# Spectral-gated image block followed by a top-2 routed expert layer

A Trainium2 kernel in raw Bass, and a series of changes to it. Each change is traced through the code, then its result is given.

The front end normalises tokens, gates feature maps and adds the result to the tokens; a router then sorts 4096 slots into 39 tiles of 128 rows. Two matmul tables over `hot` and `pay` give each tile its row indices and its gates. In the expert loop the sync queue loads fp32 weight quarters into four staging slots, the Scalar engine writes the fp16 high part and the Vector engine the low part into `wt`. The tensor engine's `step(n)` multiplies tile n by the first weights into `h_ps` and tile n - 2 by the second into `y_ps`, while Pool gathers input rows and adds output rows. Hand-placed semaphores such as `lo_done`, `xT_done`, `h_done` and `table_mm` order the engines.

## The inputs

The reference program's inputs, by name, type and shape:

~~~text
x: float32 [8, 256, 16, 16]
L0_conv_w1: float32 [8, 8]
L0_conv_b1: float32 [8]
L0_conv_gn_gamma: float32 [8]
L0_conv_gn_beta: float32 [8]
L0_conv_w_dw: float32 [8, 1, 3, 3]
L0_conv_b_dw: float32 [8]
L0_conv_w_pw: float32 [8, 8]
L0_conv_b_pw: float32 [8]
L0_conv_w_fp: float32 [8, 8]
L0_conv_b_fp: float32 [8]
L0_ffn_Wg: float32 [256, 8]
L0_ffn_W1: float32 [8, 256, 1024]
L0_ffn_b1: float32 [8, 1024]
L0_ffn_W2: float32 [8, 1024, 256]
L0_ffn_b2: float32 [8, 256]
~~~

## The kernel

This version passes the check below. Parts that the changes do not touch are left out, as marked.

~~~python
from contextlib import ExitStack
import numpy as np
import concourse.bass as bass
from concourse import mybir
ALU = mybir.AluOpType
ACT = mybir.ActivationFunctionType
AX_X = mybir.AxisListType.X
F32 = mybir.dt.float32
F16 = mybir.dt.float16
I32 = mybir.dt.int32
U32 = mybir.dt.uint32
U8 = mybir.dt.uint8
P = 128
B, C, H, W = 8, 256, 16, 16
PX = H * W
NTOK = B * PX
NBLK = NTOK // P
CG = 8
HALVES = C // P
NT = B * HALVES
PAD = H + 2
KW = W // 2 + 1
NF = H * KW
NMIX = 2 * NF + H + W
TAPS = 3
E, F, TOP_K = 8, 1024, 2
DC, FC = C // P, F // P
SLOTS_MOST = NTOK * TOP_K
TILES = SLOTS_MOST // P + E - 1
TCOL = TILES + 1
TROWS = NTOK + P
EPS_C, EPS_G = 1e-6, 1e-5
XS, WS, HS, GS = 64.0, 256.0, 16.0, 16384.0
LOW = -3e38
PIECE = DC * F
EXPERT = 4 * PIECE
EARLY = 4
FIRST = SLOTS_MOST // P // E
QUARTERS = 4
NQ = E * QUARTERS
QF = F * DC // 2
NSTG = 4
QUARTERS_FIRST = QUARTERS
QUARTERS_AHEAD = QUARTERS + 1
UNROLL = 4
LEAD = 3
NBIAS = 4
SCALES_BEHIND = 5
MULTIPLES = 1.5 * P * 2 ** 23
DVE_GATES = 12
POOL_PADS = 6
TINY = 1e-30
def _columns(widths):
    at, out = 0, {}
    for name, n in widths:
        out[name] = slice(at, at + n)
        at += n
    return out, at
CONST, NCONST = _columns([("ident", P), ("blocks", P), ("resize", H), ("own", CG),
                          ("tiles", TCOL), ("before", E * E), ("steps", NBLK), ("token", NBLK), ("rev", E),
                          ("spare", 1), ("minusrow", 1), ("spread", P), ("dft", DC * NMIX)])
C16, NC16 = _columns([("ident", P), ("earlier", P), ("ones", P), ("bias", P), ("iota", P), ("tiles", TCOL)])
PAR, NPAR = _columns([("w1", CG), ("wpw", CG), ("wdw", 9), ("b1", 1), ("gamma", 1), ("beta", 1),
                      ("bdw", 1), ("bpw", 1), ("bfp", 1), ("betarow", CG), ("wfp", CG * CG),
                      ("bpwrow", P), ("wg", HALVES * E), ("b1e", E * FC)])
def build(nc, x_tok, const, const16, params, w1, w2, b2, out):
    with ExitStack() as ctx:
        def sb(name, shape, dt=F32):
            return ctx.enter_context(nc.sbuf_tensor(name, shape, dt))
        def sem(name):
            return ctx.enter_context(nc.semaphore(name))
        xn_rows = nc.dram_tensor("xn_rows", [TROWS, C], F32, kind="Internal").ap()
        wbytes = sb("wt", [P, 2 * (E * EXPERT + NSTG * 2 * QF)], U8)
        wt = wbytes[:, :].bitcast(F16)
        late = wt[:, EARLY * EXPERT:].bitcast(F32)
# ... lines 76 to 90 left out
        cst = sb("cst", [P, NCONST])
        c16 = sb("c16", [P, NC16], F16)
        par = sb("par", [P, NPAR])
        b2t = sb("b2t", [P, NBIAS, C])
        b1t = sb("b1t", [P, NBIAS, FC])
        perm = sb("perm", [P, E], U32)
        def view(at, n, dt=F32):
            v = fb[:, at:at + n]
            return v if dt is F32 else v.bitcast(dt)
        tapw = view(1024, TAPS * 96).rearrange("p (k m) -> p k m", m=96)
        coefw = view(1312, 4 * P).rearrange("p (t m) -> p t m", m=P)
        shifted = [view(at, 512) for at in (1824, 2336, 0, 512)]
        rf = view(2848, 2 * 512).rearrange("p (s n) -> p s n", s=2)
        xc = rf
        sq = view(3872, 2 * 2 * NF).rearrange("p (s n) -> p s n", s=2)
        sig = view(4448, 2 * PX).rearrange("p (s n) -> p s n", s=2)
        def place(n, at, size):
            return wt[:, n * EXPERT + at:n * EXPERT + at + size]
        hot = place(1, 0, 2 * NBLK * P).rearrange("p (q r) -> p q r", r=P)
        xn = place(2, 0, EXPERT).bitcast(F32).rearrange("p (k n) -> p k n", n=C)
        eq = view(1152, NBLK * E).rearrange("p (k e) -> p k e", e=E)
        rest = view(1280, NBLK * E).rearrange("p (k e) -> p k e", e=E)
        pay = late[:, 0:2560].bitcast(F16).rearrange("p (q v i) -> p q v i", v=4, i=TCOL)
        xg = view(0, UNROLL * C).rearrange("p (s n) -> p s n", s=UNROLL)
        xT = view(1024, 512, F16).rearrange("p (s n) -> p s n", s=2)
        hid = view(1536, 2 * F).rearrange("p (s n) -> p s n", s=2)
        hhi = view(3584, F, F16).rearrange("p (s n) -> p s n", s=2)
        hlo = view(4608, F, F16).rearrange("p (s n) -> p s n", s=2)
        yb = view(5632, 2 * C).rearrange("p (s n) -> p s n", s=2)
        bn6 = sb("bn6", [P, NBLK, 6])
        mv = sb("mv", [P, NBLK, 2])
# ... lines 122 to 171 left out
        ps = ctx.enter_context(nc.psum_tensor("ps", [P, 8, 512], F32))
        QB, WB = [6, 7], [0, 1]
        xT_ps = ps[:, 0, 0:256]
        def h_ps(s):
            return ps[:, 1 + 2 * s:3 + 2 * s, :].rearrange("p b n -> p (b n)")
        def y_ps(s):
            return ps[:, 5 + s, :]
# ... lines 179 to 234 left out
        pay_done = sem("pay_done")
        hot_done = sem("hot_done")
        table_mm = sem("table_mm")
        table_done = sem("table_done")
# ... lines 239 to 245 left out
        hhi_done = sem("hhi_done")
        h_done = sem("h_done")
        ylo_done = sem("ylo_done")
        l2_mm = sem("l2_mm")
        y_done = sem("y_done")
        def quarter(h, part):
            at, q = h // QUARTERS * EXPERT, h % QUARTERS
            if q < DC:
                return wt[:, at + part * PIECE + q * F:at + part * PIECE + (q + 1) * F]
            at += 2 * PIECE + (q - DC) * 2 * QF
            return wt[:, at:at + 2 * QF].rearrange("p (f v d) -> p f v d", v=2, d=C)[:, :, part, :]
        def quarters_at(n):
            first = QUARTERS_FIRST if n == 0 else n + QUARTERS_AHEAD
            return range(first, min(n + QUARTERS_AHEAD + 1, NQ))
        def slot_of(u):
            return u if u < 4 else u % 2
        def staged(h):
            piece = stg[:, h % NSTG, :]
            return piece if h % QUARTERS < DC else piece.rearrange("p (f d) -> p f d", d=C)
        w1_dram = w1.rearrange("e (c p) f -> e p c f", p=P)
        w2_dram = w2.rearrange("e (c p) d -> e p c d", p=P)
        out_rows = out[0:NTOK, :].rearrange("(k p) c -> p k c", p=P)
        xn_dram = xn_rows[0:NTOK, :].rearrange("(k p) c -> p k c", p=P)
        x_dram = x_tok.rearrange("(k p) c -> p k c", p=P)
        col = lambda name, k=0: par[:, PAR[name].start + k:PAR[name].start + k + 1]
        cc = lambda name: cst[:, CONST[name]]
# ... lines 272 to 274 left out
        def _(sp):
            sp.dma_start(x_t := xt[:, 0:4, :], x_dram[:, 0:4, :]).then_inc(x_in[0], 16)
            sp.dma_start(par[:, :], params).then_inc(const_in, 16)
            sp.dma_start(cst[:, :], const).then_inc(const_in, 16)
            sp.dma_start(c16[:, :], const16).then_inc(const_in, 16)
            for q in range(1, 4):
                sp.dma_start(xt[:, 4 * q:4 * q + 4, :], x_dram[:, 4 * q:4 * q + 4, :]).then_inc(x_in[q], 16)
            sp.wait_ge(spare_zero, 1)
            sp.dma_start(xn_rows[NTOK:TROWS, :], zrow).then_inc(spare_set, 16)
            sp.dma_start(out[NTOK:TROWS, :], zrow).then_inc(spare_set, 16)
            place, expert = sp.alloc_register("place"), sp.alloc_register("expert")
            def load(h):
                if h % QUARTERS == 0:
                    sp.reg_load(expert, perm[0:1, h // QUARTERS:h // QUARTERS + 1].bitcast(I32))
                e = sp.snap(expert, min_val=0, max_val=E - 1)
                if h >= NSTG:
                    sp.wait_ge(lo_done, h - NSTG + 1)
                q = h % QUARTERS
                if q < DC:
                    src = w1_dram[bass.ds(e, 1), :, q, :].rearrange("e p f -> (e p) f")
                else:
                    n = FC // 2
                    src = w2_dram[bass.ds(e, 1), :, (q - DC) * n:(q - DC + 1) * n, :].rearrange("e p c d -> (e p) c d")
                sp.dma_start(staged(h), src).then_inc(stg_in[h % NSTG], 16)
            tile_place, tile_expert = sp.alloc_register("tile_place"), sp.alloc_register("tile_expert")
            def biases(i):
                sp.reg_load(tile_place, texp[0:1, i:i + 1])
                at = sp.snap(tile_place, min_val=0, max_val=E - 1)
                sp.reg_load(tile_expert, perm[0:1, bass.ds(at, 1)].bitcast(I32))
                e = sp.snap(tile_expert, min_val=0, max_val=E - 1)
                if i >= NBIAS:
                    sp.wait_ge(y_done, i - NBIAS + 1)
                sp.dma_start(b1t[:, i % NBIAS, :], params[:, bass.ds(e * FC + PAR["b1e"].start, FC)])\
                    .then_inc(bias_in[i % NBIAS], 16)
                sp.dma_start(b2t[:, i % NBIAS, :], b2[0:1, bass.ds(e * C, C)].broadcast_to([P, C]))\
                    .then_inc(bias_in[i % NBIAS], 16)
            def rows_out(b):
                sp.wait_ge(xn_done, 2 * b + 2)
                sp.dma_start(xn_dram[:, 2 * b:2 * b + 2, :], xn[:, 2 * b:2 * b + 2, :]).then_inc(xn_out, 16)
            for b in range(B):
                sp.wait_ge(t_done, b + 1)
                sp.dma_start(out_rows[:, 2 * b:2 * b + 2, :], xt[:, 2 * b:2 * b + 2, :]).then_inc(t_out, 16)
                if b == B - 2:
                    for early in range(B - 1):
                        rows_out(early)
            sp.wait_ge(perm_done, 1)
            for h in range(NSTG):
                load(h)
            rows_out(B - 1)
            sp.wait_ge(table_done, 2)
            for i in range(NBIAS):
                biases(i)
            for h in range(NSTG, quarters_at(0)[-1] + NSTG + 1):
                load(h)
            for n in range(1, TILES):
                if n + NBIAS - 1 < TILES:
                    biases(n + NBIAS - 1)
                for h in quarters_at(n):
                    if h + NSTG < NQ:
                        load(h + NSTG)
            sp.wait_ge(add_out, 16 * TILES)
        @block.gpsimd
        def _(pool):
            nc.gpsimd.memset(late[:, NBLK * C:NBLK * C + NT * PAD * PAD], 0.0).then_inc(pad_zero, 1)
            nc.gpsimd.memset(zrow, 0.0).then_inc(spare_zero, 1)
# ... lines 340 to 344 left out
            def scales(b):
                at = slice(2 * b, 2 * b + 2)
                pool.wait_ge(var_t, b + 1)
                g.tensor_scalar(shift64[:, at], tmv[:, at, 0], -1.0, None, ALU.mult)
                g.tensor_scalar(trs64[:, at], tmv[:, at, 1], EPS_G, 1.0 / XS ** 2, ALU.add, ALU.mult).then_inc(pool_step, 1)
                pool.wait_ge(pool_step, 2 * b + 1)
                g.tensor_tensor(out=trs64[:, at], in0=trs64[:, at], in1=minus_half[:, at], op=ALU.pow)\
                    .then_inc(pool_step, 1)
                pool.wait_ge(pool_step, 2 * b + 2)
                g.tensor_tensor(out=shift64[:, at], in0=shift64[:, at], in1=trs64[:, at], op=ALU.mult).then_inc(trs_done, 1)
# ... lines 355 to 390 left out
            def gather(i):
                g = i % UNROLL
                if i >= UNROLL:
                    pool.wait_ge(xT_mm, i - (UNROLL - 1))
                nc.gpsimd.indirect_dma_start(
                    out=xg[:, g, :], out_offset=None, in_=xn_rows,
                    in_offset=bass.IndirectOffsetOnAxis(ap=idx[:, i:i + 1].bitcast(U32), axis=0),
                ).then_inc(g_in[g], 16)
            def add(i):
                if i > 0:
                    pool.wait_ge(add_out, 16 * i)
                pool.wait_ge(y_done, i + 1)
                nc.gpsimd.indirect_dma_start(
                    out=out, out_offset=bass.IndirectOffsetOnAxis(ap=idx[:, i:i + 1].bitcast(U32), axis=0),
                    in_=yb[:, i % 2, :], in_offset=None, compute_op=ALU.add).then_inc(add_out, 16)
            for i in range(LEAD):
                gather(i)
# ... lines 408 to 413 left out
        def _(act):
            def split_hi(h):
                act.wait_ge(stg_in[h % NSTG], 16 * (h // NSTG + 1))
                nc.scalar.activation(quarter(h, 0), staged(h), ACT.Copy, scale=WS).then_inc(hi_done, 1)
            def deviation(dst, var, eps, done):
                nc.scalar.activation(dst, var, ACT.Sqrt, bias=eps[:, 0:1]).then_inc(done, 1)
# ... lines 420 to 442 left out
            def shift(u):
                act.wait_ge(taps_mm, u + 1)
                if u >= 4:
                    act.wait_ge(map_done, u - 3 if u < 6 else u - 1)
                for r in range(TAPS):
                    q = slice(32 * r, 32 * r + 32)
                    src, dst, n = max(r - 1, 0), max(1 - r, 0), H - abs(r - 1)
                    a = nc.scalar.activation(
                        shifted[slot_of(u)][q, :].rearrange("p (t h w) -> p t h w", t=2, w=W)[:, :, dst:dst + n, :],
                        ps[q, QB[u % 2], :].rearrange("p (t h w) -> p t h w", t=2, w=W)[:, :, src:src + n, :],
                        ACT.Copy)
                a.then_inc(shift_done, 1)
# ... lines 455 to 470 left out
            def sigmoids(u):
                act.wait_ge(map_done, u + 1)
                for t in (2 * u, 2 * u + 1):
                    if t == 0:
                        act.wait_ge(coef_done, 5)
                    if t >= 2:
                        act.wait_ge(z_done, t - 1)
                    nc.scalar.activation(sig[:, t % 2, :], ps[:, WB[u % 2], (t % 2) * PX:(t % 2 + 1) * PX],
                                         ACT.Sigmoid, bias=bias[:, t:t + 1]).then_inc(sig_done, 1)
            def rows(b):
                act.wait_ge(trs_done, b + 1)
                for k in (2 * b, 2 * b + 1):
                    nc.scalar.activation(xn[:, k, :], xt[:, k, :], ACT.Identity, bias=shift64[:, k:k + 1],
                                         scale=trs64[:, k:k + 1]).then_inc(xn_done, 1)
            def turned_hi(n):
                act.wait_ge(xT_mm, n + 1)
                if n >= 2:
                    act.wait_ge(l1_mm, n - 1)
                nc.scalar.activation(xT[:, n % 2, 0:C], xT_ps, ACT.Copy).then_inc(xThi_done, 1)
            for u in range(B):
                sigmoids(u)
                if u in (0, 1, 4, 5):
                    shift(u + 4 if u < 2 else u + 2)
                if u > SCALES_BEHIND:
                    rows(u - SCALES_BEHIND - 1)
            for b in range(B - SCALES_BEHIND - 1, B):
                rows(b)
            for h in range(QUARTERS_FIRST):
                split_hi(h)
            act.wait_ge(logit_done, 2)
            nc.scalar.activation(sgl[:, :, :], lg[:, :, :], ACT.Sigmoid, scale=1.0 / XS).then_inc(sigl_done, 1)
            nc.scalar.activation(scrap[:, :], eps_c, ACT.Gelu_apprx_tanh)
            turned_hi(0)
            for n in range(TILES):
                s = n % 2
                if n + 1 < TILES:
                    turned_hi(n + 1)
                for h in quarters_at(n):
                    if h == QUARTERS:
                        act.wait_ge(table_mm, 2)
                    split_hi(h)
                act.wait_ge(bias_in[n % NBIAS], 32 * (n // NBIAS + 1))
                act.wait_ge(l1_mm, n + 1)
                if n >= 2:
                    act.wait_ge(h_done, n - 1)
                for f in range(FC):
                    a = nc.scalar.activation(hid[:, s, f * P:(f + 1) * P], h_ps(s)[:, f * P:(f + 1) * P],
                                             ACT.Gelu_apprx_tanh, bias=b1t[:, n % NBIAS, f:f + 1],
                                             scale=1.0 / (XS * WS))
                a.then_inc(gelu_done, 1)
        @block.tensor
        def _(pe):
            ident = cc("ident")
            dft = cc("dft").rearrange("p (c n) -> p c n", c=DC)
            pe.wait_ge(const_in, 48)
            pe.wait_ge(small_ready, 1)
# ... lines 527 to 530 left out
            def x_logits(b):
                if b == 0:
                    pe.wait_ge(small_ready, 2)
                pe.wait_ge(tr_copied, b + 1)
                for k in range(2):
                    o = (2 * b + k) * E
                    for a in range(HALVES):
                        m = pe.matmul(ps[:, 7, o:o + E], xc[:, b % 2, a * PX + k * P:a * PX + (k + 1) * P],
                                      wgc[:, a, :], start=(b == 0 and k == 0 and a == 0), stop=(a == HALVES - 1),
                                      skip_group_check=True)
                if b == B - 1:
                    m.then_inc(x_logit_mm, 1)
# ... lines 543 to 563 left out
            pe.matmul(ps[:, 4, :], w1d[:, :], rc[:, :, :].rearrange("p t n -> p (t n)"),
                      start=True, stop=True).then_inc(gate_mm, 1)
            pe.wait_ge(tapw_done, 1)
            pe.wait_ge(padded, POOL_PADS)
            pe.wait_ge(tr_copied, B)
            def taps(u):
                if u >= 2:
                    pe.wait_ge(shift_done, u - 1)
                for k in range(TAPS):
                    m = pe.matmul(ps[0:96, QB[u % 2], :], tapw[:, k, :],
                                  xln_pad[:, 2 * u:2 * u + 2, 1:1 + H, k:k + W],
                                  start=(k == 0), stop=(k == TAPS - 1))
                m.then_inc(taps_mm, 1)
            def rest(u):
# ... lines 578 to 582 left out
                for t in (2 * u, 2 * u + 1):
                    pe.wait_ge(coef_done, t + 1 if t < 4 else t + 2)
                    pe.matmul(ps[:, WB[u % 2], (t % 2) * PX:(t % 2 + 1) * PX], coefw[:, t % 4, :], gated[:, t, :],
                              start=False, stop=False)
# ... lines 587 to 592 left out
            pe.matmul(ps[0:NT, 5, 128:256], ones_row[0:1, 0:NT],
                      par[0:1, PAR["bpwrow"]], start=False, stop=True).then_inc(small_mm, 1)
            for u in range(1, 4):
                taps(u)
# ... lines 597 to 599 left out
            pe.wait_ge(small_ready, 5)
            pe.matmul(ps[:, 5, 288:288 + NT], cc("blocks"), bterm[:, :], start=True, stop=True).then_inc(small_mm, 1)
            taps(5)
            def back(b):
# ... lines 604 to 613 left out
                for k in range(2):
                    o = (2 * b + k) * E
                    for a in range(HALVES):
                        m = pe.matmul(ps[:, 4, o:o + E], z[:, 2 * b + a, k * P:(k + 1) * P], wgc[:, a, :],
                                      start=(b == 0 and k == 0 and a == 0), stop=(a == HALVES - 1), skip_group_check=True)
                if b == B - 1:
                    m.then_inc(logit_mm, 1)
# ... lines 621 to 628 left out
            pe.wait_ge(sel_done, 1)
            ones16, before16 = c16[:, C16["ones"]], c16[:, C16["earlier"]]
            selv = sel16[:, :, :].rearrange("p k e -> p (k e)")
            pre = ps[:, 5, 0:(NBLK + 1) * E].rearrange("p (k e) -> p k e", e=E)
            pe.matmul(pre[:, 0:NBLK, :], before16, sel16[:, :, :], start=True, stop=False, skip_group_check=True)
            for k in range(NBLK):
                n = NBLK - k
                m = pe.matmul(pre[:, k + 1:NBLK + 1, :], ones16,
                              sel16[:, k:k + 1, :].broadcast_to([P, n, E]), start=False, stop=(k == NBLK - 1),
                              skip_group_check=True)
            m.then_inc(prefix_mm, 1)
            def table(v, n, bank):
                for k in range(2 * NBLK):
                    if k % NBLK == 0:
                        pe.wait_ge(hot_done, k // NBLK + 1 if v == 1 else 3)
                    m = pe.matmul(ps[:, bank, 0:n * TCOL], hot[:, k, :], pay[:, k, v:v + n, :].rearrange("p v i -> p (v i)"),
                                  start=(k == 0), stop=(k == 2 * NBLK - 1))
                m.then_inc(table_mm, 1)
            table(1, 1, 7)
            pe.wait_ge(table_done, 2)
            def turn(n):
                g = n % UNROLL
                pe.wait_ge(g_in[g], 16 * (n // UNROLL) + 16)
                for c in range(DC):
                    m = pe.transpose(xT_ps[:, c * P:(c + 1) * P], xg[:, g, c * P:(c + 1) * P], ident)
                m.then_inc(xT_mm, 1)
            expert = [pe.alloc_register(f"expert{n}") for n in range(UNROLL)]
            def load_expert(n):
                pe.reg_load(expert[n % UNROLL], texp[0:1, n:n + 1])
            def piece(e, at, n):
                return wbytes[:, bass.ds(e * (2 * EXPERT) + 2 * at, 2 * n)].bitcast(F16)
            def step(n):
                s = n % 2
                one, two = n < TILES, n >= 2
                if n % FIRST == 0 and n < FIRST * E:
                    pe.wait_ge(lo_done, QUARTERS * (n // FIRST) + DC)
                if n % FIRST == 2 and n < FIRST * E:
                    pe.wait_ge(lo_done, QUARTERS * (n // FIRST + 1))
                if one:
                    e1 = pe.snap(expert[n % UNROLL], min_val=0, max_val=E - 1)
                if two:
                    e2 = pe.snap(expert[(n - 2) % UNROLL], min_val=0, max_val=E - 1)
                if one:
                    pe.wait_ge(xT_done, n + 1)
                else:
                    pe.wait_ge(h_done, n - 1)
                for f in range(FC):
                    for c in range(DC if one else 0):
                        pe.lower_ap(piece(e1, c * F + f * P + P - 1, 1))
                        pe.lower_ap(piece(e1, PIECE + c * F + f * P + P - 1, 1))
                    if two:
                        pe.lower_ap(piece(e2, 2 * PIECE + f * 2 * C, 2 * C))
                    for c in range(DC if one else 0):
                        dst = h_ps(s)[:, f * P:(f + 1) * P]
                        hi = piece(e1, c * F + f * P, P)
                        lo = piece(e1, PIECE + c * F + f * P, P)
                        pe.matmul(dst, hi, xT[:, s, c * P:(c + 1) * P], start=(c == 0 and f % 4 == 0), stop=False,
                                  skip_group_check=True)
                        pe.matmul(dst, hi, xT[:, s, (2 + c) * P:(3 + c) * P], start=False, stop=False,
                                  skip_group_check=True)
                        m = pe.matmul(dst, lo, xT[:, s, c * P:(c + 1) * P], start=False, stop=(c == DC - 1),
                                      skip_group_check=True)
                        if (f, c) == (FC - 1, DC - 1):
                            m.then_inc(l1_mm, 1)
                    if two:
                        w = piece(e2, 2 * PIECE + f * 2 * C, 2 * C)
                        hi = piece(e2, 2 * PIECE + f * 2 * C, C)
                        pe.matmul(y_ps(s), hhi[:, s, f * P:(f + 1) * P], w, start=(f == 0), stop=False)
                        m = pe.matmul(y_ps(s)[:, 0:C], hlo[:, s, f * P:(f + 1) * P], hi, start=False,
                                      stop=(f == FC - 1))
                        if f == FC - 1:
                            m.then_inc(l2_mm, 1)
                    if f == 1 and n + 1 < TILES:
                        turn(n + 1)
                    if f == FC // 2 and n + 1 < TILES:
                        load_expert(n + 1)
            turn(0)
            load_expert(0)
            for n in range(TILES + 2):
                if n == 2:
                    table(2, 2, 6)
                step(n)
        @block.vector
        def _(dve):
            v = nc.vector
            steps = [0]
            def link(ins):
                steps[0] += 1
                ins.then_inc(dve_step, 1)
                dve.wait_ge(dve_step, steps[0])
            def split_lo(h):
                dve.wait_ge(hi_done, h + 1)
                v.scalar_tensor_tensor(out=quarter(h, 1), in0=staged(h), scalar=WS, in1=quarter(h, 0),
                                       op0=ALU.mult, op1=ALU.subtract).then_inc(lo_done, 1)
            def diag(dst, row):
                return v.tensor_tensor(out=dst.rearrange("p (g c) -> p g c", c=CG),
                                       in0=cc("blocks").rearrange("p (g c) -> p g c", c=CG),
                                       in1=row.unsqueeze(1).broadcast_to([P, P // CG, CG]), op=ALU.mult)
# ... lines 727 to 730 left out
            def stats_c(b):
                if b % 2 == 0:
                    dve.wait_ge(x_in[b // 2], 16)
                for k in (2 * b, 2 * b + 1):
                    ins = v.bn_stats(bn6[:, k, :], xt[:, k, :])
                link(ins)
                for k in (2 * b, 2 * b + 1):
                    ins = v.bn_aggr(mv[:, k, :], bn6[:, k, :])
                ins.then_inc(var_c, 1)
            def norm_c(b):
                dve.wait_ge(dev_c, b + 1)
                link(v.reciprocal(rstd[:, 2 * b:2 * b + 2], dev[:, 2 * b:2 * b + 2]))
                for k in (2 * b, 2 * b + 1):
                    ins = v.tensor_scalar(xln_tok[:, k, :], xt[:, k, :], mv[:, k, 0:1], rstd[:, k:k + 1],
                                          ALU.subtract, ALU.mult)
                ins.then_inc(ln_done, 1)
            def power(t):
                dve.wait_ge(sq_done, t + 1)
                if t == 0:
                    dve.wait_ge(spare_set, 32)
                v.scalar_tensor_tensor(out=mag[:, t, :], in0=sq[:, t % 2, 0:NF], scalar=TINY, in1=sq[:, t % 2, NF:2 * NF],
                                       op0=ALU.max, op1=ALU.add).then_inc(mag_done, 1)
# ... lines 753 to 760 left out
            link(v.tensor_reduce(out=m1, in_=par[:, PAR["betarow"]], axis=AX_X, op=ALU.max))
            v.tensor_scalar(prow[:, CG:2 * CG], par[:, PAR["betarow"]], m1, None, ALU.subtract).then_inc(exp_in, 1)
            dve.wait_ge(exp_done, 1)
            link(v.tensor_reduce(out=pcol[:, 1:2], in_=e1, axis=AX_X, op=ALU.add))
# ... lines 765 to 779 left out
            for k in range(TAPS * TAPS):
                ins = v.tensor_scalar(tapw[:, k % TAPS, k // TAPS * 32:k // TAPS * 32 + P // CG], group,
                                      pcol[:, 5 + k:6 + k], None, ALU.mult)
            ins.then_inc(tapw_done, 1)
            dve.wait_ge(small_mm, 1)
            for a in range(HALVES):
# ... lines 786 to 825 left out
            def gate(t):
                dve.wait_ge(gate_row, t + 1)
                gv = gated[:, t].rearrange("p (h w) -> p h w", w=W)
                v.tensor_tensor(out=gv, in0=gv, in1=sg[:, t, H:H + W].unsqueeze(1).broadcast_to([P, H, W]),
                                op=ALU.mult).then_inc(gated_done, 1)
# ... lines 831 to 852 left out
            for t in range(NT):
                ins = v.bn_aggr(gmv[:, t, :], gbn6[:, t, :])
            ins.then_inc(var_g, 1)
            dve.wait_ge(dev_g, 1)
            link(v.reciprocal(grs[:, :], grs[:, :]))
# ... lines 858 to 862 left out
            link(v.scalar_tensor_tensor(out=bterm[:, :], in0=s2c[:, :], scalar=col("beta"), in1=bterm[:, :],
                                        op0=ALU.mult, op1=ALU.subtract))
            v.tensor_scalar(bterm[:, :], bterm[:, :], pcol[:, 15:16], None, ALU.add).then_inc(small_ready, 1)
            def weigh(t):
                if t >= 4:
                    dve.wait_ge(map_done, t // 2 - 1)
                v.tensor_scalar(coefw[:, t % 4, :], cc("blocks"), coef[:, t:t + 1], None, ALU.mult).then_inc(coef_done, 1)
            dve.wait_ge(dve_step, steps[0])
            for t in range(4):
# ... lines 872 to 875 left out
            dve.wait_ge(small_mm, 4)
            v.tensor_scalar(bias[:, :], ps[:, 5, 288:288 + NT], col("bfp"), None, ALU.add).then_inc(coef_done, 1)
            def apply_gate(t):
                dve.wait_ge(sig_done, t + 1)
                v.tensor_tensor(out=z[:, t, :].rearrange("p (h w) -> p h w", w=W), in0=inner(t, 1)[:, 0],
                                in1=sig[:, t % 2, :].rearrange("p (h w) -> p h w", w=W), op=ALU.mult).then_inc(z_done, 1)
            def add_x(b):
                dve.wait_ge(zt_done, b + 1)
                v.tensor_tensor(out=xt[:, 2 * b:2 * b + 2, :], in0=ps[:, 2 + b % 2, :].rearrange("p (k c) -> p k c", c=C),
                                in1=xt[:, 2 * b:2 * b + 2, :], op=ALU.add).then_inc(t_done, 1)
            def stats_t(b):
                dve.wait_ge(t_done, b + 1)
                for k in (2 * b, 2 * b + 1):
                    ins = v.bn_stats(bn6[:, k, :], xt[:, k, :])
                link(ins)
                for k in (2 * b, 2 * b + 1):
                    ins = v.bn_aggr(tmv[:, k, :], bn6[:, k, :])
                ins.then_inc(var_t, 1)
            for b in range(B + 2):
                if b < B:
# ... lines 896 to 942 left out
            def choose(dst, src):
                link(v.tensor_tensor(out=picked, in0=pick, in1=src.unsqueeze(1).broadcast_to([P, TOP_K, NBLK, E]),
                                     op=ALU.mult))
                link(v.tensor_reduce(out=dst, in_=picked, axis=AX_X, op=ALU.add))
# ... lines 947 to 953 left out
            iota16, tiles16 = c16[:, C16["iota"]], c16[:, C16["tiles"]]
            over_tiles = lambda x, n: x.unsqueeze(2).broadcast_to([P, n, TCOL])
            flat = lambda x: x.rearrange("p a k -> p (a k)")
            link(v.tensor_scalar(place16[:, 0], minus_row, -1.0, None, ALU.mult))
            v.tensor_tensor(out=pay[:, :, 0, :], in0=tiles16.unsqueeze(1).broadcast_to([P, 2 * NBLK, TCOL]),
                            in1=over_tiles(flat(place16[:, 1]), 2 * NBLK), op=ALU.is_equal).then_inc(pay_done, 1)
            for a in range(TOP_K):
                half = slice(a * NBLK, (a + 1) * NBLK)
                v.tensor_tensor(out=hot[:, half, :], in0=iota16.unsqueeze(1).broadcast_to([P, NBLK, P]),
                                in1=place16[:, 0, a].unsqueeze(2).broadcast_to([P, NBLK, P]), op=ALU.is_equal)
                dve.wait_ge(pay_done, 1)
                v.tensor_tensor(out=pay[:, half, 1, :], in0=pay[:, half, 0, :], in1=over_tiles(tok16[:, :], NBLK),
                                op=ALU.mult).then_inc(hot_done, 1)
            link(v.scalar_tensor_tensor(out=tcnt[:, 2, :], in0=tcnt[:, 1, :], scalar=1.0 / P, in1=tcnt[:, 0, :],
                                        op0=ALU.mult, op1=ALU.add))
# ... lines 969 to 971 left out
            dve.wait_ge(table_mm, 1)
            link(v.scalar_tensor_tensor(out=found[:, :], in0=ps[:, 7, 0:TCOL], scalar=0.0,
                                        in1=cc("minusrow").broadcast_to([P, TCOL]), op0=ALU.is_lt, op1=ALU.mult))
            v.scalar_tensor_tensor(out=idx[:, :], in0=ps[:, 7, 0:TCOL], scalar=cc("spare"), in1=found[:, :],
                                   op0=ALU.add, op1=ALU.add).then_inc(table_done, 1)
            link(v.tensor_tensor(out=texpf[:, :, :], in0=cc("tiles").unsqueeze(2).broadcast_to([P, TCOL, E]),
                                 in1=tcnt[:, 2, :].unsqueeze(1).broadcast_to([P, TCOL, E]), op=ALU.is_ge))
            link(v.tensor_reduce(out=texpc[:, :], in_=texpf[:, :, :], axis=AX_X, op=ALU.add))
            v.tensor_scalar(texp[:, :], texpc[:, :], float(E - 1), None, ALU.min).then_inc(table_done, 1)
            def rows_T(n):
                dve.wait_ge(xThi_done, n + 1)
                at = xT[:, n % 2, :]
                v.tensor_tensor(out=at[:, C:2 * C], in0=xT_ps, in1=at[:, 0:C], op=ALU.subtract).then_inc(xT_done, 1)
            for h in range(DC):
                split_lo(h)
            rows_T(0)
            for h in range(DC, QUARTERS_FIRST):
                split_lo(h)
            dve.wait_ge(sigl_done, 1)
            choose(psum_pick[:, 1], sgl[:, :, :])
            link(v.tensor_scalar(place16[:, 2], psum_pick[:, 1], GS, None, ALU.mult))
            link(v.scalar_tensor_tensor(out=place16[:, 3], in0=psum_pick[:, 1], scalar=GS, in1=place16[:, 2],
                                        op0=ALU.mult, op1=ALU.subtract))
            for n in (2, 3):
                ins = v.tensor_tensor(out=pay[:, :, n, :], in0=pay[:, :, 0, :], in1=over_tiles(flat(place16[:, n]), 2 * NBLK),
                                      op=ALU.mult)
            ins.then_inc(hot_done, 1)
            def halves(n):
                s = n % 2
                dve.wait_ge(gelu_done, n + 1)
                if n >= 2:
                    dve.wait_ge(l2_mm, n - 1)
                v.tensor_scalar(hhi[:, s, :], hid[:, s, :], HS, None, ALU.mult).then_inc(hhi_done, 1)
                dve.wait_ge(hhi_done, n + 1)
                v.scalar_tensor_tensor(out=hlo[:, s, :], in0=hid[:, s, :], scalar=HS, in1=hhi[:, s, :],
                                       op0=ALU.mult, op1=ALU.subtract).then_inc(h_done, 1)
            def scaled(n):
                s = n % 2
                dve.wait_ge(l2_mm, n + 1)
                dve.wait_ge(bias_in[n % NBIAS], 32 * (n // NBIAS + 1))
                if n >= 2:
                    dve.wait_ge(add_out, 16 * n - 16)
                v.scalar_tensor_tensor(out=yb[:, s, :], in0=b2t[:, n % NBIAS, :], scalar=WS * HS, in1=y_ps(s)[:, C:2 * C],
                                       op0=ALU.mult, op1=ALU.add).then_inc(ylo_done, 1)
                dve.wait_ge(ylo_done, n + 1)
                v.tensor_tensor_reduce(out=yb[:, s, :], in0=y_ps(s)[:, 0:C], in1=yb[:, s, :], scale=gates[:, n:n + 1],
                                       scalar=0.0, op0=ALU.add, op1=ALU.add, accum_out=s2c[:, 0:1]).then_inc(y_done, 1)
            for n in range(TILES + 2):
                if n == 2:
                    dve.wait_ge(table_mm, 2)
                    unscale = 1.0 / (GS * WS * HS)
                    link(v.tensor_scalar(gates[:, :], ps[:, 6, 0:TCOL], unscale, None, ALU.mult))
                    link(v.scalar_tensor_tensor(out=gates[:, :], in0=ps[:, 6, TCOL:2 * TCOL], scalar=unscale,
                                                in1=gates[:, :], op0=ALU.mult, op1=ALU.add))
                if 1 <= n <= TILES:
                    halves(n - 1)
                if n + 1 < TILES:
                    rows_T(n + 1)
                for h in quarters_at(n):
                    split_lo(h)
                if n >= 2:
                    scaled(n - 2)
def _constants():
    p = np.arange(P)
    c = np.zeros((P, NCONST), np.float32)
    c[:, CONST["ident"]] = np.eye(P)
    c[:, CONST["blocks"]] = p[:, None] // CG == p[None, :] // CG
    pos = np.clip((np.arange(H) + 0.5) * (CG / H) - 0.5, 0, CG - 1)
    lo = np.floor(pos).astype(int)
    resize = np.zeros((CG, H))
    np.add.at(resize, (lo, np.arange(H)), 1 - (pos - lo))
    np.add.at(resize, (np.minimum(lo + 1, CG - 1), np.arange(H)), pos - lo)
    c[:, CONST["resize"]] = resize[p % CG] / KW
    c[:, CONST["own"]] = p[:, None] % CG == np.arange(CG)
    c[:, CONST["tiles"]] = np.arange(TCOL)
    c[:, CONST["before"]] = (np.arange(E)[None, :] < np.arange(E)[:, None]).ravel()
    c[:, CONST["steps"]] = P * np.arange(NBLK)
    c[:, CONST["token"]] = P * np.arange(NBLK)[None, :] + p[:, None] - NTOK
    c[:, CONST["rev"]] = E - np.arange(E)
    c[:, CONST["minusrow"]] = -p[:, None]
    c[:, CONST["spare"]] = NTOK + p[:, None]
    c[:, CONST["spread"]] = p[:, None] % 32 == p[None, :] // CG
    px = np.arange(PX)
    n = np.arange(NF)
    turns = (np.outer(px // W, n // KW) % H) / H + (np.outer(px % W, n % KW) % W) / W
    quarter = np.round(turns * 4 * 4).astype(int) % 16
    cos = np.cos(2 * np.pi * np.arange(16) / 16)
    cos[[4, 12]] = 0
    dft = np.concatenate([cos[quarter], cos[(quarter - 4) % 16]], 1) / np.sqrt(PX)
    dft = np.concatenate([dft, px[:, None] // W == np.arange(H), px[:, None] % W == np.arange(W)], 1)
    c[:, CONST["dft"]] = dft.reshape(DC, P, NMIX).transpose(1, 0, 2).reshape(P, -1)
    h = np.zeros((P, NC16), np.float16)
    h[:, C16["ident"]] = np.eye(P)
    h[:, C16["earlier"]] = p[:, None] < p[None, :]
    h[:, C16["ones"]] = 1
    h[[0, 32], C16["bias"]] = HS
    h[:, C16["iota"]] = p[None, :]
    h[:, C16["tiles"]] = np.arange(TCOL)
    return c, h
def kernel(**inputs):
# ... lines 1072 to 1078 left out
    par[:, PAR["w1"]] = np.tile(g["w1"].T, (n, 1))
    par[:, PAR["wpw"]] = np.tile(g["w_pw"].T, (n, 1))
    par[:, PAR["wdw"]] = np.tile(g["w_dw"].reshape(CG, 9), (n, 1))
    for name, key in (("b1", "b1"), ("gamma", "gn_gamma"), ("beta", "gn_beta"), ("bdw", "b_dw"), ("bpw", "b_pw"), ("bfp", "b_fp")):
        par[:, PAR[name]] = np.tile(g[key][:, None], (n, 1))
    par[:, PAR["betarow"]] = g["gn_beta"][None, :]
    par[:, PAR["wfp"]] = g["w_fp"].reshape(1, -1)
    par[:, PAR["bpwrow"]] = np.tile(g["b_pw"], n)[None, :]
# ... lines 1087 to 1097 left out
    aps = [nc.dram_tensor(k, v.shape, mybir.dt.from_np(v.dtype), kind="ExternalInput").ap() for k, v in arrays.items()]
    out = nc.dram_tensor("out", (TROWS, C), F32, kind="ExternalOutput").ap()
# ... lines 1100 to 1104 left out
~~~

## The check

Each version is built for the chip and then run in the instruction-level simulator with its race detector on. The run must end, and the outputs must be finite and agree with the reference within bounds. A version can fail by a data race (a PSUM bank conflict among them), a semaphore race, a deadlock, NaN or inf, wrong values, a read of memory that it has not written, or a refusal by the build. The simulator fills memory that was never written with NaN and refuses most reads of bytes that still belong to an earlier tile.

## Change 1, to the kernel above

~~~diff
--- before.py
+++ after.py
@@ -41,7 +41,7 @@
 QF = F * DC // 2
 NSTG = 4
 QUARTERS_FIRST = QUARTERS
-QUARTERS_AHEAD = QUARTERS + 1
+QUARTERS_AHEAD = QUARTERS
 UNROLL = 4
 LEAD = 3
 NBIAS = 4
@@ -106,7 +106,7 @@
         sig = view(4448, 2 * PX).rearrange("p (s n) -> p s n", s=2)
         def place(n, at, size):
             return wt[:, n * EXPERT + at:n * EXPERT + at + size]
-        hot = place(1, 0, 2 * NBLK * P).rearrange("p (q r) -> p q r", r=P)
+        hot = place(3, 0, 2 * NBLK * P).rearrange("p (q r) -> p q r", r=P)
         xn = place(2, 0, EXPERT).bitcast(F32).rearrange("p (k n) -> p k n", n=C)
         eq = view(1152, NBLK * E).rearrange("p (k e) -> p k e", e=E)
         rest = view(1280, NBLK * E).rearrange("p (k e) -> p k e", e=E)
@@ -255,8 +255,9 @@
             at += 2 * PIECE + (q - DC) * 2 * QF
             return wt[:, at:at + 2 * QF].rearrange("p (f v d) -> p f v d", v=2, d=C)[:, :, part, :]
         def quarters_at(n):
-            first = QUARTERS_FIRST if n == 0 else n + QUARTERS_AHEAD
-            return range(first, min(n + QUARTERS_AHEAD + 1, NQ))
+            if n == 0:
+                return range(0)
+            return range(QUARTERS if n == 1 else n + QUARTERS_AHEAD, min(n + QUARTERS_AHEAD + 1, NQ))
         def slot_of(u):
             return u if u < 4 else u % 2
         def staged(h):
@@ -324,7 +325,7 @@
             sp.wait_ge(table_done, 2)
             for i in range(NBIAS):
                 biases(i)
-            for h in range(NSTG, quarters_at(0)[-1] + NSTG + 1):
+            for h in range(NSTG, NSTG + QUARTERS_FIRST):
                 load(h)
             for n in range(1, TILES):
                 if n + NBIAS - 1 < TILES:
@@ -506,7 +507,7 @@
                 if n + 1 < TILES:
                     turned_hi(n + 1)
                 for h in quarters_at(n):
-                    if h == QUARTERS:
+                    if h == 3 * QUARTERS:
                         act.wait_ge(table_mm, 2)
                     split_hi(h)
                 act.wait_ge(bias_in[n % NBIAS], 32 * (n // NBIAS + 1))
@@ -668,6 +669,8 @@
                     e1 = pe.snap(expert[n % UNROLL], min_val=0, max_val=E - 1)
                 if two:
                     e2 = pe.snap(expert[(n - 2) % UNROLL], min_val=0, max_val=E - 1)
+                if n == 2:
+                    pe.wait_ge(h_done, 1)
                 if one:
                     pe.wait_ge(xT_done, n + 1)
                 else:
@@ -705,8 +708,8 @@
             turn(0)
             load_expert(0)
             for n in range(TILES + 2):
-                if n == 2:
-                    table(2, 2, 6)
+                if n == 3:
+                    table(2, 2, 7)
                 step(n)
         @block.vector
         def _(dve):
@@ -982,20 +985,22 @@
                 dve.wait_ge(xThi_done, n + 1)
                 at = xT[:, n % 2, :]
                 v.tensor_tensor(out=at[:, C:2 * C], in0=xT_ps, in1=at[:, 0:C], op=ALU.subtract).then_inc(xT_done, 1)
-            for h in range(DC):
+            def gate_pay():
+                for n in (2, 3):
+                    ins = v.tensor_tensor(out=pay[:, :, n, :], in0=pay[:, :, 0, :],
+                                          in1=over_tiles(flat(place16[:, n]), 2 * NBLK), op=ALU.mult)
+                ins.then_inc(hot_done, 1)
+            for h in range(QUARTERS_FIRST - 1):
                 split_lo(h)
             rows_T(0)
-            for h in range(DC, QUARTERS_FIRST):
-                split_lo(h)
+            split_lo(QUARTERS_FIRST - 1)
             dve.wait_ge(sigl_done, 1)
             choose(psum_pick[:, 1], sgl[:, :, :])
+            rows_T(1)
             link(v.tensor_scalar(place16[:, 2], psum_pick[:, 1], GS, None, ALU.mult))
             link(v.scalar_tensor_tensor(out=place16[:, 3], in0=psum_pick[:, 1], scalar=GS, in1=place16[:, 2],
                                         op0=ALU.mult, op1=ALU.subtract))
-            for n in (2, 3):
-                ins = v.tensor_tensor(out=pay[:, :, n, :], in0=pay[:, :, 0, :], in1=over_tiles(flat(place16[:, n]), 2 * NBLK),
-                                      op=ALU.mult)
-            ins.then_inc(hot_done, 1)
+            rows_T(2)
             def halves(n):
                 s = n % 2
                 dve.wait_ge(gelu_done, n + 1)
@@ -1016,19 +1021,21 @@
                 dve.wait_ge(ylo_done, n + 1)
                 v.tensor_tensor_reduce(out=yb[:, s, :], in0=y_ps(s)[:, 0:C], in1=yb[:, s, :], scale=gates[:, n:n + 1],
                                        scalar=0.0, op0=ALU.add, op1=ALU.add, accum_out=s2c[:, 0:1]).then_inc(y_done, 1)
-            for n in range(TILES + 2):
+            for n in range(1, TILES + 2):
+                if n <= TILES:
+                    halves(n - 1)
+                if n == 1:
+                    gate_pay()
+                if 2 <= n < TILES - 1:
+                    rows_T(n + 1)
+                for h in quarters_at(n):
+                    split_lo(h)
                 if n == 2:
                     dve.wait_ge(table_mm, 2)
                     unscale = 1.0 / (GS * WS * HS)
-                    link(v.tensor_scalar(gates[:, :], ps[:, 6, 0:TCOL], unscale, None, ALU.mult))
-                    link(v.scalar_tensor_tensor(out=gates[:, :], in0=ps[:, 6, TCOL:2 * TCOL], scalar=unscale,
+                    link(v.tensor_scalar(gates[:, :], ps[:, 7, 0:TCOL], unscale, None, ALU.mult))
+                    link(v.scalar_tensor_tensor(out=gates[:, :], in0=ps[:, 7, TCOL:2 * TCOL], scalar=unscale,
                                                 in1=gates[:, :], op0=ALU.mult, op1=ALU.add))
-                if 1 <= n <= TILES:
-                    halves(n - 1)
-                if n + 1 < TILES:
-                    rows_T(n + 1)
-                for h in quarters_at(n):
-                    split_lo(h)
                 if n >= 2:
                     scaled(n - 2)
 def _constants():
~~~

The change moves `hot` to `place(3)`, defers later quarter splits, shifts the gate table to bank 7 after `step(2)`, hoists `rows_T(1)` and `rows_T(2)`, and adds a `h_done` wait. Two things are to be checked: whether every `step` still finds `h_ps`, `hhi` and `hlo` ready under the new order, and whether `hot` and `pay` stay intact until the second `table` has read them.

In the vector loop `halves(n - 1)` stands before `rows_T(n + 1)` for n from 2 on. So from `step(3)` on, the `xT_done` count a step waits for comes from behind `halves` of the tile two earlier, on a queue the Trainium skill's PSUM page calls strict FIFO; `halves` itself waits for the gelu that reads `h_ps`. Of the steps with `two` true, only `step(2)` has its `rows_T` ahead of `halves(0)`, and there `pe.wait_ge(h_done, 1)` orders it. `halves(0)` needs `gelu_done` 1, which follows `step(0)`, so no circle forms.

`hot` fills elements 24576 to 28672 of `wt`, the homes of quarters 12 and 13; `pay` begins at 32768, quarter 16. The Scalar engine splits quarters 4 to 11 in trips 1 to 7 and meets `act.wait_ge(table_mm, 2)` before quarter 12, so both buffers outlive the table's reads.

`gate_pay()` gives `hot_done` 3 in vector trip 1, before trip 2 waits for the table. Bank 7 was read into `idx` before `table_done` 2, and `y_ps` uses banks 5 and 6, so the new bank is free.

Verdict: it passes the check.

Result: the version passed the check.

## Change 2, on top of change 1

~~~diff
--- before.py
+++ after.py
@@ -507,7 +507,7 @@
                 if n + 1 < TILES:
                     turned_hi(n + 1)
                 for h in quarters_at(n):
-                    if h == 3 * QUARTERS:
+                    if h == QUARTERS:
                         act.wait_ge(table_mm, 2)
                     split_hi(h)
                 act.wait_ge(bias_in[n % NBIAS], 32 * (n // NBIAS + 1))
@@ -646,6 +646,8 @@
                                   start=(k == 0), stop=(k == 2 * NBLK - 1))
                 m.then_inc(table_mm, 1)
             table(1, 1, 7)
+            for k in range(24):
+                pe.matmul(ps[:, 3, :], c16[:, C16["ones"]], c16[:, 0:512], start=True, stop=True)
             pe.wait_ge(table_done, 2)
             def turn(n):
                 g = n % UNROLL
~~~

The change moves the Scalar engine's `table_mm` wait from quarter 12 to quarter 4 and adds 24 matmuls into bank 3 after the first `table`. Two things are to be checked: whether `table(2, 2, 7)` can finish without anything the Scalar engine issues after that wait, and whether bank 3 holds nothing still needed when those matmuls write it and `step(1)` then starts its sums afresh.

`quarters_at(1)` is 4 and 5, so the moved wait stands in scalar trip 1, behind `turned_hi(2)` and the gelu of trip 0. `table(2, 2, 7)` follows `step(2)`, which waits for `lo_done` 4, `xT_done` 3 and `h_done` 1. Splits 0 to 3 precede the vector loop, `rows_T(2)` itself waits only for `turned_hi(2)`, and `halves(0)` needs `gelu_done` 1. The table's `hot_done` 3 comes from `gate_pay()`, ahead of `split_lo(4)`. Every scalar input is issued before the wait, so `table_mm` reaches 2.

Bank 3 was read by `add_x` as `ps[:, 2 + b % 2, :]`. `stats_t` holds the vector queue for `t_done` of its batch, in the part ahead of the `hot` writes, and `table(1, 1, 7)` has waited for `hot_done` 2. The added matmuls read 512 of the 680 constant columns of `c16`.

`step(1)` opens bank 3 at f = 0 with `start` true. By the Trainium skill's PSUM page this clears the whole bank's written bits, so f = 1 to 3 overwrite the leftover sums.

Verdict: it passes the check.

Result: the version passed the check.

## Change 3, on top of change 1

~~~diff
--- before.py
+++ after.py
@@ -41,7 +41,7 @@
 QF = F * DC // 2
 NSTG = 4
 QUARTERS_FIRST = QUARTERS
-QUARTERS_AHEAD = QUARTERS
+QUARTERS_AHEAD = QUARTERS + 1
 UNROLL = 4
 LEAD = 3
 NBIAS = 4
@@ -646,6 +646,8 @@
                                   start=(k == 0), stop=(k == 2 * NBLK - 1))
                 m.then_inc(table_mm, 1)
             table(1, 1, 7)
+            for k in range(24):
+                pe.matmul(ps[:, 3, :], c16[:, C16["ones"]], c16[:, 0:512], start=True, stop=True)
             pe.wait_ge(table_done, 2)
             def turn(n):
                 g = n % UNROLL
~~~

The change raises `QUARTERS_AHEAD` by one, so each weight quarter from 6 on is split an iteration earlier, and adds 24 matmuls into bank 3 after the first `table`. Two things are to be checked: whether the `load` order on the sync queue delivers each quarter before `split_hi` needs it without a circular wait, and whether bank 3 is free of live data when those matmuls write it.

With `QUARTERS_AHEAD` at 5, trip 1 takes quarters 4, 5 and 6, and trip n from 2 on takes quarter n + 5. The sync queue sends loads 4 to 7 ahead of its loop, on `lo_done` 1 to 4, which precede the vector loop; they serve scalar trips 1 and 2. Sync trip 1 waits for `y_done` 1, then sends quarters 8 to 10 on `lo_done` 5 to 7. These counts come from vector trips 2 and 1, and quarter 8 is first needed in scalar trip 3.

From sync trip 2 on, trip n loads quarter n + 9 for scalar trip n + 4. It waits for `y_done` n and `lo_done` n + 6, produced in vector trips n + 1 and n. Every wait points to earlier work, so no circle exists.

Bank 3's earlier reader is `add_x`. `stats_t` waits for its `t_done` on the vector queue, before that queue raises `hot_done` to 2, which `table(1, 1, 7)` requires. The added sums are unread, and `step(1)` restarts the bank with `start` true at f = 0.

Verdict: it passes the check.

Result: the version passed the check.

## Change 4, on top of change 3

~~~diff
--- before.py
+++ after.py
@@ -41,7 +41,7 @@
 QF = F * DC // 2
 NSTG = 4
 QUARTERS_FIRST = QUARTERS
-QUARTERS_AHEAD = QUARTERS + 1
+QUARTERS_AHEAD = QUARTERS
 UNROLL = 4
 LEAD = 3
 NBIAS = 4
@@ -671,8 +671,6 @@
                     e1 = pe.snap(expert[n % UNROLL], min_val=0, max_val=E - 1)
                 if two:
                     e2 = pe.snap(expert[(n - 2) % UNROLL], min_val=0, max_val=E - 1)
-                if n == 2:
-                    pe.wait_ge(h_done, 1)
                 if one:
                     pe.wait_ge(xT_done, n + 1)
                 else:
~~~

The change lowers `QUARTERS_AHEAD` by one and removes the tensor engine's wait on `h_done` before `step(2)`. Two things are to be checked: whether the gelu of tile 0 has finished reading `h_ps(0)` before `step(2)` overwrites it, and whether the remaining waits order `halves(0)`'s writes of `hhi` and `hlo` before `step(2)` reads them.

`step(2)` writes `h_ps(0)`, which the gelu of scalar trip 0 reads. The step's wait for `xT_done` 3 is met by `rows_T(2)`, which waits for `turned_hi(2)`. That instruction stands in scalar trip 1, behind the gelu on a queue the Trainium skill's PSUM page calls strict FIFO. The sums of tile 0 are read in time.

`step(2)` also has `two` true and reads `hhi[:, 0, 0:128]` in its first f. Its remaining waits ahead of that read are `lo_done` 4 and `xT_done` 3. The vector stream meets both before its loop, while `halves(0)`, the writer of that slot, comes only in trip 1. Once `rows_T(2)` completes, the tensor engine needs six 128-column matmuls to reach the read, against a 1024-column write just starting. No line orders them.

The bytes of that read are columns 3584 to 3648 of `fb`, inside `xc`, which held fp32 values. Low halves of fp32 words taken as fp16 include exponents of all ones, so NaN enters the product. `hlo` is equally unordered but is read after `hhi`.

Verdict: it produces NaN or inf.

Result: the version produced NaN or inf.

~~~text
NonfiniteError: fb has 249 nan elements, 1.519775390625%
~~~

## Change 5, to the kernel above

~~~diff
--- before.py
+++ after.py
@@ -41,7 +41,7 @@
 QF = F * DC // 2
 NSTG = 4
 QUARTERS_FIRST = QUARTERS
-QUARTERS_AHEAD = QUARTERS + 1
+QUARTERS_AHEAD = QUARTERS
 UNROLL = 4
 LEAD = 3
 NBIAS = 4
@@ -106,7 +106,7 @@
         sig = view(4448, 2 * PX).rearrange("p (s n) -> p s n", s=2)
         def place(n, at, size):
             return wt[:, n * EXPERT + at:n * EXPERT + at + size]
-        hot = place(1, 0, 2 * NBLK * P).rearrange("p (q r) -> p q r", r=P)
+        hot = place(3, 0, 2 * NBLK * P).rearrange("p (q r) -> p q r", r=P)
         xn = place(2, 0, EXPERT).bitcast(F32).rearrange("p (k n) -> p k n", n=C)
         eq = view(1152, NBLK * E).rearrange("p (k e) -> p k e", e=E)
         rest = view(1280, NBLK * E).rearrange("p (k e) -> p k e", e=E)
@@ -255,8 +255,9 @@
             at += 2 * PIECE + (q - DC) * 2 * QF
             return wt[:, at:at + 2 * QF].rearrange("p (f v d) -> p f v d", v=2, d=C)[:, :, part, :]
         def quarters_at(n):
-            first = QUARTERS_FIRST if n == 0 else n + QUARTERS_AHEAD
-            return range(first, min(n + QUARTERS_AHEAD + 1, NQ))
+            if n == 0:
+                return range(0)
+            return range(QUARTERS if n == 1 else n + QUARTERS_AHEAD, min(n + QUARTERS_AHEAD + 1, NQ))
         def slot_of(u):
             return u if u < 4 else u % 2
         def staged(h):
@@ -324,7 +325,7 @@
             sp.wait_ge(table_done, 2)
             for i in range(NBIAS):
                 biases(i)
-            for h in range(NSTG, quarters_at(0)[-1] + NSTG + 1):
+            for h in range(NSTG, NSTG + QUARTERS_FIRST):
                 load(h)
             for n in range(1, TILES):
                 if n + NBIAS - 1 < TILES:
@@ -645,6 +646,8 @@
                                   start=(k == 0), stop=(k == 2 * NBLK - 1))
                 m.then_inc(table_mm, 1)
             table(1, 1, 7)
+            for k in range(24):
+                pe.matmul(ps[:, 3, :], c16[:, C16["ones"]], c16[:, 0:512], start=True, stop=True)
             pe.wait_ge(table_done, 2)
             def turn(n):
                 g = n % UNROLL
@@ -982,16 +985,14 @@
                 dve.wait_ge(xThi_done, n + 1)
                 at = xT[:, n % 2, :]
                 v.tensor_tensor(out=at[:, C:2 * C], in0=xT_ps, in1=at[:, 0:C], op=ALU.subtract).then_inc(xT_done, 1)
-            for h in range(DC):
-                split_lo(h)
-            rows_T(0)
-            for h in range(DC, QUARTERS_FIRST):
+            for h in range(QUARTERS_FIRST):
                 split_lo(h)
             dve.wait_ge(sigl_done, 1)
             choose(psum_pick[:, 1], sgl[:, :, :])
             link(v.tensor_scalar(place16[:, 2], psum_pick[:, 1], GS, None, ALU.mult))
             link(v.scalar_tensor_tensor(out=place16[:, 3], in0=psum_pick[:, 1], scalar=GS, in1=place16[:, 2],
                                         op0=ALU.mult, op1=ALU.subtract))
+            rows_T(0)
             for n in (2, 3):
                 ins = v.tensor_tensor(out=pay[:, :, n, :], in0=pay[:, :, 0, :], in1=over_tiles(flat(place16[:, n]), 2 * NBLK),
                                       op=ALU.mult)
~~~

The change moves `hot` to `place(3)`, empties `quarters_at(0)`, lowers `QUARTERS_AHEAD`, puts `rows_T(0)` after the gate selection, and adds 24 matmuls into bank 3. Two things are to be checked: whether `table(2, 2, 6)` can complete while the Scalar engine waits for `table_mm` at quarter 4, and whether bank 3 is free when those matmuls write it.

`quarters_at(0)` is empty, so quarter 4 and its wait for `table_mm` 2 fall in scalar trip 1, behind `turned_hi(2)`. `table(2, 2, 6)` follows `step(1)`. `step(0)` needs `rows_T(0)`, which stands behind the wait for `sigl_done`; the Scalar engine raises that before `turned_hi(0)`. `step(1)` needs `xT_done` 2, from vector trip 0 and `turned_hi(1)` in scalar trip 0. `hot_done` 3 comes from the `pay` products ahead of the vector loop. Nothing here uses scalar work behind the wait, so the table completes.

`hot` now covers quarters 12 and 13, first split in scalar trip 8, and `pay` starts at quarter 16. Both lie behind the wait. Bank 6 is read into `gates` ahead of `rows_T(3)`, which releases `step(3)`, the first writer of `y_ps(1)`.

Bank 3 was read by `add_x`, whose `t_done` the vector queue awaits in `stats_t` before writing `hot`; `table(1, 1, 7)` waits for both `hot` halves. `step(1)` restarts bank 3 with `start` true, discarding the added sums.

Verdict: it passes the check.

Result: the version passed the check.
